# A change to a kernel

A Trainium2 kernel in raw Bass. Each change is traced through the code before it is run; then its result is given, and at the end why.

## The inputs

The reference program's inputs, by name, type and shape:

~~~text
x: float32 [1250, 512]
src: int32 [20000]
dst: int32 [20000]
edge_attr_8: float32 [20000, 8]
edge_type_2: int32 [20000]
edge_weight: float32 [20000]
L0_gnn_weight: float32 [512, 512]
L0_gnn_bias: float32 [512]
L1_gnn_basis1: float32 [30, 512, 512]
L1_gnn_att1: float32 [2, 30]
L1_gnn_gate_w1: float32 [2, 512, 1]
L1_gnn_root1: float32 [512, 512]
L1_gnn_bias1: float32 [512]
L1_gnn_basis2: float32 [30, 512, 512]
L1_gnn_att2: float32 [2, 30]
L1_gnn_gate_w2: float32 [2, 512, 1]
L1_gnn_root2: float32 [512, 512]
L1_gnn_bias2: float32 [512]
L2_gnn_W: float32 [512, 512]
L2_gnn_b: float32 [512]
L3_gnn_Wq: float32 [512, 512]
L3_gnn_bq: float32 [512]
L3_gnn_Wk: float32 [512, 512]
L3_gnn_bk: float32 [512]
L3_gnn_Wv: float32 [512, 512]
L3_gnn_bv: float32 [512]
L3_gnn_Wo: float32 [512, 512]
L3_gnn_bo: float32 [512]
~~~

## The kernel

This version passes the check below. Parts that the changes do not touch are left out, as marked.

~~~python
from contextlib import ExitStack
import concourse.bass as bass
from concourse import mybir
F32 = mybir.dt.float32
# ... lines 5 to 11 stand in the diff
P = 128
NODES = 1250
NT = -(-NODES // P)
NN = NT * P
D = 512
FT = D // P
EDGES = 20000
EC = 125
CH = EDGES // EC
HALF = CH // 2
HEADS = 8
DK = D // HEADS
BASES = 30
BJ = BASES * FT
RELS = 2
EPS = 1e-5
CW = 32
TT = NN // CW
MA = 4
MH = CW * MA
PIECES = [(0, 512), (512, 1024), (1024, NN)]
HOTS = 8
FIXED = 4
MORE = 2
BIG = 1e30
QUADS = 2
RB = 256
NRB = NN // RB
STEPS = QUADS * NRB * NT
MSCALE = 64.0
LAST = NODES - (NT - 1) * P
REAL = [(0, 512), (512, 1024), (1024, NODES)]
MIXES = P // 4
BC = 8
GC = 2
BATCHES = CH // BC
BSCALE = 32768.0
DUMP = NN * NN
BIASES = ["b0", "bias1", "bias2", "b2", "bv", "bo"]
ZF = 40
ZS = 1
ZE = 3
ZB = 24
ZK = 8
M0 = 8
def gnn_resnorm(nc, a, out):
    ctx = ExitStack()
    with ctx:
        def sb(name, shape, dt):
            return ctx.enter_context(nc.sbuf_tensor(name, shape, dt))
        def sem(name):
            return ctx.enter_context(nc.semaphore(name))
        def dram(name, shape, dt):
# ... lines 65 to 71 stand in the diff
        X = XX[:, 0:NT * D].rearrange("p (k f) -> p k f", k=NT)
        XT = XX[:, NT * D:].rearrange("p (f n) -> p f n", f=FT)
        R1 = sb("R1", [P, 2 * NT * NN], F16)
        R2 = sb("R2", [P, NT * NN], F32)
        R3 = sb("R3", [P, RELS * FT * NN], F32)
        W = sb("W", [P, 3, FT, D], F32)
        ident = sb("ident", [P, P], F32)
        ident16 = sb("ident16", [P, P], F16)
        ones = sb("ones", [P, P], F32)
        ones16 = sb("ones16", [P, P], F16)
        b16 = sb("b16", [P, 2, D], F16)
        attbd = sb("attbd", [P, 2, RELS, FT], F32)
        stat = sb("stat", [P, 16], F32)
        gw16 = sb("gw16", [P, 2, 2, FT, RELS], F16)
        gate = sb("gate", [P, NT, RELS], F32)
        qkb = sb("qkb", [DK, 2, HEADS], F32)
        w_b = W[:, :, :, :].rearrange("p a b c -> p (a b c)")
        r1 = R1[:, :]
        r1f = R1[:, :].bitcast(F32)
        r2 = R2[:, :]
        r3 = R3[:, :]
        CT = R1[:, :].rearrange("p (r k n) -> p r k n", r=2, k=NT)
        A16 = r2.bitcast(F16).rearrange("p (q k n) -> p q k n", q=2, k=NT)
        own = XX[:, :].bitcast(F16).rearrange("p (c m w) -> p c m w", c=CH, m=MA)
        hot = r3[:, 0:HOTS * NN // 2].bitcast(F16).rearrange("p (s r) -> p s r", s=HOTS)
        stage16 = r3[:, HOTS * NN // 2:HOTS * NN // 2 + 4 * NN // 2].bitcast(F16).rearrange("p (s r) -> p s r", s=4)
        assert HOTS * NN // 2 == NT * D and NT * D + FT * D <= RELS * FT * NN
        o = 0
        def in_w(n):
            nonlocal o
            o += n
            assert o <= 3 * FT * D
            return w_b[:, o - n:o]
# ... lines 105 to 111 stand in the diff
        key = r3[:, NT * D + 2 * NN:NT * D + 2 * NN + CH]
        o = 0
        def tmp(n):
            nonlocal o
            o += n
            assert o <= NT * NN
            return r1f[:, o - n:o]
        src_i = tmp(CH).bitcast(I32)
        dst_i = tmp(CH).bitcast(I32)
        typ_i = tmp(CH).bitcast(I32)
        wgt = tmp(CH)
        dcm_i = tmp(2 * EC).bitcast(I32).rearrange("p (g e) -> p g e", g=2)
        dcm = tmp(2 * EC).rearrange("p (g e) -> p g e", g=2)
        ext = tmp(4)
        diag4 = tmp(4 * HALF).rearrange("p (q c) -> p q c", q=4)
        crow = tmp(4 * HALF)
        ramp = tmp(CH)
        inside = tmp(CH)
        cond = tmp(CH)
        val = tmp(CH)
        bound = tmp(2)
        lohi = tmp(2)
        tabi = tmp(3).bitcast(I32)
        upper = tmp(TT)
        attin = tmp(2 * RELS)
        jmask = tmp(FT)
        jp = tmp(2)
        jpi = tmp(2).bitcast(I32)
        visits = tmp(1)
        rowf = tmp(CH)
        parts_i = tmp(CH).bitcast(I32)
        parts = tmp(CH)
        part_col = tmp(CH)
# ... lines 145 to 201 left out
        bsrc_c = tmp2(2 * EC).bitcast(I32).rearrange("p (g e) -> p g e", g=2)
        bdst_c = tmp2(2 * EC).bitcast(I32).rearrange("p (g e) -> p g e", g=2)
        bsrc_t = tmp2(CH).bitcast(I32)
        bdst_t = tmp2(CH).bitcast(I32)
# ... lines 206 to 215 left out
        idx = kept(CH).bitcast(I32)
# ... lines 217 to 220 left out
        first = kept(BC)
# ... lines 222 to 277 left out
        tab_out = sem("tab_out")
        tab_in = sem("tab_in")
# ... lines 280 to 365 left out
        v_done = sem("v_done")
        v_made = sem("v_made")
        mt_done = sem("mt_done")
        nmask_made = sem("nmask_made")
        s_done = sem("s_done")
        s_used = sem("s_used")
        mxk_made = sem("mxk_made")
        mxt_done = sem("mxt_done")
        mx_made = sem("mx_made")
        mx_out = [sem(f"mx_out{q}") for q in range(QUADS)]
        mrow_in = [sem(f"mrow_in{q}") for q in range(QUADS)]
        kone_made = sem("kone_made")
        wo_in = sem("wo_in")
        bias_rd = [sem(f"bias_rd{i}") for i in range(NB)]
        st_done = sem("st_done")
        e_made = sem("e_made")
        p_made = sem("p_made")
        pv_done = sem("pv_done")
        den_read = sem("den_read")
        den_first_read = sem("den_first_read")
        rden_made = sem("rden_made")
        y_read = sem("y_read")
        y_made = sem("y_made")
        yh_made = sem("yh_made")
        yl_made = sem("yl_made")
        woh_made = sem("woh_made")
        wol_made = sem("wol_made")
        p_done = sem("p_done")
        r_made = sem("r_made")
        stats_made = sem("stats_made")
        std4_made = sem("std4_made")
        out_sem = sem("out_sem")
        block = ctx.enter_context(nc.Block())
# ... lines 399 to 419 stand in the diff
        ZRELS = {1: RELS, 2: RELS, 3: 1}
        Z0 = {1: 0, 2: RELS * NT, 3: 2 * RELS * NT}
        NORMS = {0: 0, 2: 1, 3: 2}
        ZBATCH = 8
        def portions(o_, t):
            if o_ < FT - 1 and t < 16:
                piece, at = 3 * (t // 8) + min(t % 8 // 3, 2), t % 8
                part = [at % 3] if at < 6 else [0, 1] if at == 6 else [2]
                return [("q", 6 * (o_ + 1) + piece, n) for n in part]
            if o_ < FT - 1 and t < 19:
                return [("v", 1 + o_, t - 16)]
            if o_ == 2 and t == 19:
                return [("m", 0, 2)]
            if o_ == FT - 1 and t < 18:
                return [("v", FT + t // 3, t % 3)]
            return []
        def group(g):
            o_, r = divmod(g, 6)
            which, p_ = (r % 2, r // 2) if o_ == 0 else (r // 3, r % 3)
            return o_, which, p_
        def finished(o_, t):
            return [(kind, g) for kind, g, n in portions(o_, t) if n == 2]
        def lessened(o_, t):
            return [6 * (o_ + 1) + n for n, at in enumerate((4, 7, 9, 12, 15, 17)) if at == t and o_ < FT - 1]
        turns = [("q", g) for g in range(6)] + [("v", 0)]
        turns += [w for o_ in range(FT) for t in range(2 * NT) for w in finished(o_, t)] + [("m", 1)]
        turn_bank = [4, 5, 6, 7, 4, 5] + [6 + s % 2 for s in range(6, len(turns))]
        def BANK_OF(kind, g):
            return turn_bank[turns.index((kind, g))]
        def TURNED(i):
            return PS[:, 2 * (i % 2):2 * (i % 2) + 2, :].rearrange("p a b -> p (a b)").bitcast(F16)
        def mixes_of(i):
            ends = (M0, M0 + 1, M0 + 4, M0 + 7, M0 + 10, M0 + 13, M0 + 16, M0 + 20, MIXES, MIXES, MIXES)
# ... lines 453 to 461 left out
        ORDER = [(t, q) for q in range(QUADS) for t in range(NB)]
        ORDER += [(t, q) for t in range(NB, NRB * NT - NB) for q in range(QUADS)]
        ORDER += [(t, q) for q in range(QUADS) for t in range(NRB * NT - NB, NRB * NT)]
        LATE = [n for n in range(STEPS - NB, STEPS)]
        def steps_done(rb, q):
            return ORDER.index((rb * NT + NT - 1, q)) + 1
        def PROJECTED(i):
            return 0 if i == NT - 1 else 7
        def width(rb):
            return min(RB, NODES - rb * RB)
        @block.sync
        def _(sp):
            sp.dma_start(dcm_i[0:HALF, :, :], a["dst_c"].rearrange("(g c) e -> c g e", g=2)).then_inc(ends_in, 16)
            sp.dma_start(src_i, a["src_t"]).then_inc(edges_in, 16)
            sp.dma_start(dst_i, a["dst_t"]).then_inc(edges_in, 16)
            sp.dma_start(typ_i, a["type_t"]).then_inc(edges_in, 16)
            sp.dma_start(wgt, a["weight_t"]).then_inc(edges_in, 16)
            for i in range(2):
                sp.dma_start(gw[:, i, :, :], a[f"gate_w{i + 1}_t"].rearrange("p (t r) -> p t r", r=RELS)).then_inc(
                    small_in, 16)
            sp.dma_start(qkb[:, 0, :], a["bq_t"]).then_inc(small_in, 16)
            sp.dma_start(qkb[:, 1, :], a["bk_t"]).then_inc(small_in, 16)
            sp.wait_ge(brow_zero, 1)
            for n, name in enumerate(BIASES):
                sp.dma_start(brow[32 * (n % 4):32 * (n % 4) + 2, n // 4, :],
                             a[name].rearrange("(u n) -> u n", u=1).broadcast_to([2, D])).then_inc(small_in, 16)
            def load_basis(m):
                layer, s = divmod(m, MIXES)
                landed = basis2_in[m % 4] if layer else basis_in[m % 4]
                sp.dma_start(BASIS(m).rearrange("p c n -> p (c n)"), a[f"basis{layer + 1}_s"][s]).then_inc(landed, 16)
            def mixed(m):
                if m % MIXES < MIXES - 4:
# ... lines 494 to 502 stand in the diff
                k, j = divmod(t, 4)
                if t == 8:
                    sp.wait_ge(b16_made, 1)
                if t == 24:
                    sp.wait_ge(w_stored, 64 * M0 // 2)
                if t == TT - 1:
                    sp.wait_ge(sup_kept, 1)
                    load_basis(M0)
                sp.wait_ge(copied, t + 1)
                sp.dma_start(A16[32 * j:32 * j + 32, 0, k, :], stage16[96:128, j, :]).then_inc(stored[j], 16)
                for r in range(RELS):
                    sp.dma_start(CT[32 * j:32 * j + 32, r, k, :], stage16[32 * r:32 * r + 32, j, :]).then_inc(
                        stored[j], 16)
            def weights_in(layer):
                for r in range(RELS):
                    for q in range(2):
                        sp.dma_start(W16[:, r, q, :, :],
                                     w_d[layer][FT * r:FT * (r + 1), :, q, :].rearrange("j p n -> p j n")).then_inc(
                                         w_in[layer], 16)
            def load_whole(n, name):
                sp.dma_start(SPLITS[n][0].rearrange("p t n -> p (t n)"), a[name]).then_inc(late_in[n], 16)
            sp.wait_ge(sup_kept, 2)
            sp.dma_start(X[:, 0:2, :].rearrange("p k f -> p (k f)"), a["x"][:, 0:2 * D]).then_inc(x_in[0], 16)
            load_basis(M0 + 1)
            for j in range(4):
                sp.wait_ge(stored[j], 48 * (NT + 1))
            sp.wait_ge(fixed_up, TT)
            for m in range(M0 + 2, M0 + 4):
                load_basis(m)
            sp.dma_start(X[:, 2:NT, :].rearrange("p k f -> p (k f)"), a["x"][:, 2 * D:]).then_inc(x_in[1], 16)
            for m in range(M0, MIXES):
                mixed(m)
# ... lines 535 to 615 left out
        def _(pool):
            pool.memset(brow, 0.0).then_inc(brow_zero, 1)
            pool.iota(iota16, [[1, NN]], base=0, channel_multiplier=0,
                      allow_small_or_imprecise_dtypes=True).then_inc(const, 1)
            pool.iota(pidx[:, :], [[0, 1]], base=0, channel_multiplier=1,
                      allow_small_or_imprecise_dtypes=True).then_inc(const, 1)
            pool.iota(jpi[:, 0:1], [[0, 1]], base=0, channel_multiplier=1).then_inc(const, 1)
# ... lines 623 to 629 left out
            for m in (ident, ident16):
                pool.affine_select(out=m[:, :], in_=m[:, :], compare_op=ALU.not_equal, fill=1.0,
                                   base=0, pattern=[[-1, P]], channel_multiplier=1).then_inc(const, 1)
            pool.affine_select(out=upper, in_=upper, compare_op=ALU.is_ge, fill=0.0,
                               base=0, pattern=[[1, TT]], channel_multiplier=-1).then_inc(const, 1)
# ... lines 635 to 663 left out
            pool.iota(bramp, [[-1, GC * EC]], base=GC * EC, channel_multiplier=0,
                      allow_small_or_imprecise_dtypes=True).then_inc(bramp_made, 1)
            pool.wait_ge(zero_out, 16 * ZF)
            for b in range(BATCHES):
# ... lines 668 to 671 left out
                for c in range(b * BC, (b + 1) * BC):
                    if c and c % GC == 0:
                        pool.wait_ge(scattered, 16 * c)
                    pool.indirect_dma_start(bias_d, bass.IndirectOffsetOnAxis(ap=idx[:, c:c + 1], axis=0),
                                            attr[:, c, :], None, bounds_check=DUMP + GC * P - 1, oob_is_err=True,
                                            compute_op=ALU.add).then_inc(scattered, 16)
# ... lines 678 to 680 left out
        def _(dve):
            V = nc.vector
            chain = [0]
            def step(ins):
                chain[0] += 1
                ins.then_inc(vs, 1)
                dve.wait_ge(vs, chain[0])
# ... lines 688 to 691 left out
            step(V.tensor_scalar(jpi[:, 1:2], jpi[:, 0:1], FT - 1, None, ALU.bitwise_and))
# ... lines 693 to 703 left out
            step(V.tensor_scalar(flat(base[0:EC, :, :]), iota16[0:EC, 0:TT], float(NN), None, ALU.mult))
            V.tensor_scalar(bound[0:TT, 0:1], pidx[0:TT, :], float(CW), None, ALU.mult)
            step(V.tensor_scalar(bound[0:TT, 1:2], pidx[0:TT, :], float(CW), float(CW - 1), ALU.mult, ALU.add))
            step(V.tensor_scalar(ramp[0:TT, :], iota16[0:TT, 0:CH], -1.0, float(CH), ALU.mult, ALU.add))
            dve.wait_ge(ext_t, 1)
            step(V.tensor_copy(crow[0:TT, :], mm_out(0, 4 * HALF, TT)))
            step(V.tensor_scalar(inside[0:TT, :], crow[0:TT, 0:CH], bound[0:TT, 1:2], None, ALU.is_le))
            step(V.scalar_tensor_tensor(cond[0:TT, :], crow[0:TT, CH:2 * CH], bound[0:TT, 0:1], inside[0:TT, :],
                                        ALU.is_ge, ALU.mult))
            step(V.tensor_tensor(val[0:TT, :], cond[0:TT, :], ramp[0:TT, :], ALU.mult))
            step(V.tensor_reduce(lohi[0:TT, 0:1], val[0:TT, :], AX.X, ALU.max))
            step(V.tensor_scalar(lohi[0:TT, 0:1], lohi[0:TT, 0:1], -1.0, float(CH), ALU.mult, ALU.add))
            step(V.tensor_scalar(lohi[0:TT, 0:1], lohi[0:TT, 0:1], float(CH - FIXED - 1), None, ALU.min))
            step(V.tensor_scalar(ramp[0:TT, :], iota16[0:TT, 0:CH], 1.0, None, ALU.add))
            step(V.tensor_tensor(val[0:TT, :], cond[0:TT, :], ramp[0:TT, :], ALU.mult))
            step(V.tensor_reduce(lohi[0:TT, 1:2], val[0:TT, :], AX.X, ALU.max))
            step(V.scalar_tensor_tensor(lohi[0:TT, 1:2], lohi[0:TT, 0:1], float(FIXED + 1), lohi[0:TT, 1:2], ALU.add, ALU.max))
            V.scalar_tensor_tensor(visits[0:TT, :], lohi[0:TT, 1:2], -float(FIXED), lohi[0:TT, 0:1], ALU.add,
                                   ALU.subtract).then_inc(ready, 1)
            dve.wait_ge(edges_in, 64)
            step(V.tensor_copy(rowf[0:EC, :], src_i[0:EC, :]))
            step(V.tensor_copy(part_col[0:EC, :], dst_i[0:EC, :]))
            step(V.tensor_scalar(parts_i[0:EC, :], part_col[0:EC, :], 1.0 / CW, None, ALU.mult))
            step(V.tensor_copy(parts[0:EC, :], parts_i[0:EC, :]))
            step(V.scalar_tensor_tensor(part_col[0:EC, :], parts[0:EC, :], -float(CW), part_col[0:EC, :], ALU.mult,
                                        ALU.add))
            for test, by in ((ALU.is_lt, -1.0), (ALU.is_ge, 1.0)):
                edge = 0.0 if by < 0 else float(CW)
                step(V.tensor_scalar(over[0:EC, :], part_col[0:EC, :], edge, by, test, ALU.mult))
                step(V.tensor_tensor(parts[0:EC, :], parts[0:EC, :], over[0:EC, :], ALU.add))
                step(V.scalar_tensor_tensor(part_col[0:EC, :], over[0:EC, :], -float(CW), part_col[0:EC, :], ALU.mult,
                                            ALU.add))
            step(V.scalar_tensor_tensor(key[0:EC, :], parts[0:EC, :], float(NN), rowf[0:EC, :], ALU.mult, ALU.add))
            V.tensor_scalar(valA[0:EC, :, 0], typ_i[0:EC, :], 0, None, ALU.is_equal)
            V.tensor_scalar(valA[0:EC, :, 1], typ_i[0:EC, :], 0, None, ALU.not_equal)
# ... lines 739 to 745 stand in the diff
            step(V.tensor_tensor(eq[0:EC, :, :],
                                 part_col[0:EC, :].rearrange("p (c u) -> p c u", u=1).broadcast_to([EC, CH, CW]),
                                 iota16[0:EC, 0:CW].rearrange("p (u w) -> p u w", u=1).broadcast_to([EC, CH, CW]),
                                 ALU.is_equal))
            V.tensor_copy(rowf[0:EC, 0:1], rowf[0:EC, 0:1]).then_inc(ready, 1)
            V.tensor_tensor(own[0:EC, 0:CH, :, :],
                            eq[0:EC, 0:CH, :].rearrange("p c (u w) -> p c u w", u=1).broadcast_to(
                                [EC, CH, MA, CW]),
                            valA[0:EC, 0:CH, :].rearrange("p c (m u) -> p c m u", u=1).broadcast_to(
                                [EC, CH, MA, CW]), ALU.mult).then_inc(own_made, 1)
            dve.wait_ge(zero_out, 16 * ZS)
            dve.wait_ge(sup_done, NT)
# ... lines 758 to 788 stand in the diff
            step(V.tensor_copy(gw16[:, 0, :, :, :], gw))
            V.tensor_tensor(gw16[:, 1, :, :, :], gw, gw16[:, 0, :, :, :], ALU.subtract)
            step(V.tensor_reduce(lowrow, ident[:, :].rearrange("p (g u) -> p g u", u=32)[:, :, 1], AX.X, ALU.add))
            step(V.tensor_scalar(lowrow, lowrow, -1.0, None, ALU.mult))
            step(V.tensor_copy(b16[:, :, :], brow))
            V.scalar_tensor_tensor(b16[:, :, :], b16[:, :, :], lowrow, brow, ALU.mult, ALU.add).then_inc(b16_made, 1)
            with dve.Fori(1, NT) as t4:
                windows(t4)
            dve.wait_ge(built, TT + 1)
            V.tensor_copy(SUP[:, 0, :, :].rearrange("p k f -> p (k f)"),
                          w_b[:, 0:NT * D // 2].bitcast(F16)).then_inc(sup_kept, 1)
            dve.wait_ge(built, TT + 2)
            V.tensor_copy(SUP[:, 1, 0:6, :].rearrange("p k f -> p (k f)"),
                          w_b[:, NT * D // 2:(NT + 6) * D // 2].bitcast(F16))
            V.tensor_copy(SUP[:, 1, 6:NT, :].rearrange("p k f -> p (k f)"),
                          r3[:, NT * D + 3 * NN + CH:NT * D + 3 * NN + CH + 4 * D // 2].bitcast(F16)).then_inc(sup_kept, 1)
            def turned_low(n, i):
                dve.wait_ge(xth_made, (n - 1) * NT + i + 1)
                V.tensor_tensor(XT16[:, 1, :, i * P:(i + 1) * P],
                                PS[:, 6 + i % 2, :].rearrange("p (a b) -> p a b", a=FT),
                                XT16[:, 0, :, i * P:(i + 1) * P], ALU.subtract).then_inc(xt_made, 1)
            def mixed_low(m):
                h = m % 2
                dve.wait_ge(wh_made, m + 1)
                V.tensor_tensor(WST(m)[:, h, 1, :], mm_out(MIXED(m), D), WST(m)[:, h, 0, :],
                                ALU.subtract).then_inc(wl_made, 1)
            def split_low(n):
                src, slot = SPLITS[n]
                dve.wait_ge(w16h_made, n + 1)
                V.tensor_tensor(W16[:, slot, 1, :, :], src, W16[:, slot, 0, :, :], ALU.subtract).then_inc(w16_made, 1)
            def norm(s, i):
                dve.wait_ge(o_done, s * NT + i + 1)
                z = mm_out(SUM_BANK(s, i), D)
                x = X[:, i, :]
                if s == 3:
                    V.scalar_tensor_tensor(x, z, dis[:, i:i + 1], x, ALU.mult, ALU.add).then_inc(o_used, 1)
                else:
                    V.tensor_tensor(x, z, x, ALU.add).then_inc(o_used, 1)
# ... lines 827 to 851 left out
            for k in range(1, NT):
                z_low(1, k)
                if k == 4:
# ... lines 855 to 857 left out
                    V.scalar_tensor_tensor(bdf[0:HALF, :, :], bdf[0:HALF, :, :], float(NN), bsf[0:HALF, :, :],
                                           ALU.mult, ALU.add).then_inc(keyc_made, 1)
                    V.tensor_copy(bkey[0:EC, :], bdst_t[0:EC, :])
                    step(V.tensor_copy(btf[0:EC, :], bsrc_t[0:EC, :]))
                    V.scalar_tensor_tensor(bkey[0:EC, :], bkey[0:EC, :], float(NN), btf[0:EC, :],
                                           ALU.mult, ALU.add).then_inc(bkey_made, 1)
                if k == 5:
                    V.tensor_reduce(bmax[0:EC, :], attr[0:EC, :, :].rearrange("p c h -> p h c"), AX.X,
                                    ALU.max).then_inc(bmax_made, 1)
                    for e in range(GC):
                        V.tensor_scalar(own_ramp[:, e:e + 1], pidx, -1.0, float((GC - e) * EC), ALU.mult, ALU.add)
                    for e in range(GC):
                        ins = V.tensor_scalar(own_dump[:, e:e + 1], pidx, float(DUMP + e * P), None, ALU.add)
# ... lines 871 to 885 left out
            def matched(b, lows=()):
# ... lines 887 to 905 left out
                step(V.tensor_reduce(first[0:EC, :], BMW[0:EC, :, :], AX.X, ALU.max))
# ... lines 907 to 910 left out
                V.tensor_tensor(notrep[0:EC, :].rearrange("p (g i) -> p g i", i=GC),
                                first[0:EC, :].rearrange("p (g i) -> p g i", i=GC),
# ... lines 913 to 919 left out
                step(V.tensor_tensor(idx[0:EC, cs], moved[0:EC, :], bkey[0:EC, cs], ALU.add))
                low()
            def summed_low(b):
                cs = slice(b * BC, (b + 1) * BC)
                dve.wait_ge(bsh_made, b + 1)
                V.tensor_tensor(attr[0:EC, cs, :],
                                PS[0:EC, GATHERED(b), 0:16 * BC].rearrange("p (c m) -> p c m", c=BC)[:, :, HEADS:],
                                attr[0:EC, cs, :], ALU.add).then_inc(bsl_made, 1)
# ... lines 928 to 940 left out
            def summed_counts(i):
                dve.wait_ge(o_done, 2 * NT + i + 1)
                cols = slice(i * P, (i + 1) * P)
                step(V.tensor_tensor(CT[:, 0, :, cols], CT[:, 0, :, cols], CT[:, 1, :, cols], ALU.add))
                blk = CT[:, 0, i, cols]
                V.tensor_tensor(blk, blk, ident16[:, :], ALU.add).then_inc(csum_made, 1)
# ... lines 947 to 982 left out
            def row_max(idx):
# ... lines 984 to 986 left out
                V.tensor_tensor_reduce(out=junk[:, 0:NODES],
                                       in0=PS[:, b0:b0 + 3, :].rearrange("p a b -> p (a b)")[:, 0:NODES],
                                       in1=nmask[:, i, 0:NODES], scale=1.0, scalar=-3e38, op0=ALU.add, op1=ALU.max,
# ... lines 990 to 1034 left out
            def inverted(rb, q, half):
                lo, hi = half * RB // 2, min((half + 1) * RB // 2, width(rb))
                if (rb, q) != (NRB - 1, 0):
                    dve.wait_ge(den_read, rb + 1)
                V.reciprocal(rden[:, q, lo:hi], rden[:, q, lo:hi]).then_inc(rden_made, 1)
# ... lines 1040 to 1055 left out
            def residual(i):
                dve.wait_ge(p_done, i + 1)
                V.tensor_tensor(X[:, i, :], mm_out(PROJECTED(i), D), X[:, i, :], ALU.add).then_inc(r_made, 1)
# ... lines 1059 to 1061 left out
            def inverses(k, lo, hi):
                dve.wait_ge(std4_made, k + 1)
                step(V.reciprocal(rstds[:, lo:hi], rstds[:, lo:hi]))
            def normalised(lo, hi):
                for i in range(lo, hi):
# ... lines 1067 to 1101 left out
        def _(act):
# ... lines 1103 to 1105 left out
            for i in range(2):
                lo, hi = i * NT // 2, (i + 1) * NT // 2
                act.dma_start(XTP[:, lo:hi, :, :].rearrange("p k f n -> p (k f n)"),
                              a["xt"][:, lo * D:hi * D]).then_inc(xtp_in[i], 16)
# ... lines 1110 to 1120 left out
                                   scale=attin[0:BJ, i:i + 1])
            ins.then_inc(attbd_made, 1)
            def mix_stored(g):
                layer, s = 2 * g // MIXES, 2 * g % MIXES
                act.wait_ge(wl_made, 2 * g + 2)
                for c in range(4):
                    dst = w_d[layer].rearrange("j (s c) q n -> c j s q n", c=4)
                    act.dma_start(dst[c, :, s:s + 2, :, :],
                                  WST(2 * g)[32 * c:32 * c + RELS * FT, :, :, :]).then_inc(w_stored, 16)
            def first_high(i):
                act.wait_ge(sup_done, i + 1)
                S.activation(SUPS[0][i], mm_out(6 + i % 2, D), ACT.Copy).then_inc(suph_made, 1)
            def first_low(i):
                act.wait_ge(sup_less, i + 1)
                S.activation(SUPS[1][i], mm_out(6 + i % 2, D), ACT.Copy).then_inc(sup_made, 1)
            def first_mix_high(m):
                if m % 2 == 0 and m >= 4:
                    act.wait_ge(w_stored, 64 * (m // 2 - 1))
                act.wait_ge(w_done, m + 1)
                S.activation(WST(m)[:, m % 2, 0, :], mm_out(MIXED(m), D), ACT.Copy).then_inc(wh_made, 1)
            def first_mix_low(m):
                act.wait_ge(w_less, m + 1)
                S.activation(WST(m)[:, m % 2, 1, :], mm_out(MIXED(m), D), ACT.Copy).then_inc(wl_made, 1)
                if m % 2:
                    mix_stored(m // 2)
            for i in range(NT + 1):
                if i < NT:
                    first_high(i)
                if i >= 1:
                    first_low(i - 1)
                if i >= 2:
                    if i - 2 < M0:
                        first_mix_high(i - 2)
# ... lines 1154 to 1160 stand in the diff
                    act.wait_ge(built, t4 * 4 + (j + 3))
                    act.wait_ge(stored[j], t4 * 48 + 48)
                    banks = PS[:, 3 * (j % 2):3 * (j % 2) + 3, :].rearrange("p a b -> p (a b)")
                    S.activation(stage16[:, j, :], banks[:, 0:NN], ACT.Copy).then_inc(copied, 1)
                    act.wait_ge(fixed_up, t4 * 4 + (j + 1))
                    S.activation(flat(A16[32 * j:32 * j + 32, 1, bass.ds(t4, 1), :]), banks[96:128, 0:NN],
                                 ACT.Copy).then_inc(evicted, 1)
            def transposed(n, i):
                act.wait_ge(xt_done, (n - 1) * NT + i + 1)
                S.activation(XT16[:, 0, :, i * P:(i + 1) * P],
                             PS[:, 6 + i % 2, :].rearrange("p (a b) -> p a b", a=FT), ACT.Copy).then_inc(xth_made, 1)
            def mixed_high(m):
                g, h = m // 2, m % 2
                if h == 0 and m % MIXES >= 4:
                    act.wait_ge(w_stored, 64 * (g - 1))
                act.wait_ge(w_done, m + 1)
                S.activation(WST(m)[:, h, 0, :], mm_out(MIXED(m), D), ACT.Copy).then_inc(wh_made, 1)
                if h == 0 and m % MIXES and m != M0:
                    mix_stored(g - 1)
            def split_high(n):
                src, slot = SPLITS[n]
                act.wait_ge(late_in[n], 16)
                if n == 1:
                    act.wait_ge(o_done, 2 * NT)
                elif n in (2, 3):
                    act.wait_ge(zz_done, Z0[3])
                elif n == 4:
                    act.wait_ge(o_done, 3 * NT)
                elif n == 5:
                    act.wait_ge(zz_done, Z0[3] + NT)
                S.activation(W16[:, slot, 0, :, :], src, ACT.Copy).then_inc(w16h_made, 1)
            def deviation(s, i):
                act.wait_ge(var_made, NORMS[s] * NT + i + 1)
                S.activation(std, mv[:, 1:2], ACT.Sqrt, bias=eps).then_inc(std_made, 1)
            def gates_opened(layer, lo, hi):
# ... lines 1196 to 1198 left out
                S.activation(gate[:, lo:hi, :].rearrange("p a b -> p (a b)"), PS[:, 3, RELS * lo:RELS * hi],
                             ACT.Sigmoid).then_inc(gate_made, 1)
                act.wait_ge(gate_made, 2 * layer + 1 + (lo > 0))
# ... lines 1202 to 1280 left out
            def high_part(g):
                o_, which, p_ = group(g)
                lo, hi = PIECES[p_]
                act.wait_ge(q_done, g + 1)
                for e in range(2):
                    h = 2 * o_ + e
                    ins = S.activation((QHH, KHL)[which][0:DK, h, lo:hi],
                                       PS[DK * e:DK * (e + 1), BANK_OF("q", g), 0:hi - lo],
                                       ACT.Identity, bias=qkb[:, which, h:h + 1])
                ins.then_inc(qkh_made, 1)
            def low_part(g):
                o_, which, p_ = group(g)
                lo, hi = PIECES[p_]
                act.wait_ge(ql_done, g + 1)
                for e in range(2):
                    h = 2 * o_ + e
                    low = KHL[DK:P, h, lo:hi] if which else QL[0:DK, h, lo:hi]
                    ins = S.activation(low, PS[DK * e:DK * (e + 1), BANK_OF("q", g), 0:hi - lo], ACT.Identity,
# ... lines 1299 to 1357 left out
            def deviations(k, lo, hi):
                act.wait_ge(stats_made, hi)
                S.activation(rstds[:, lo:hi], mvs[:, lo:hi, 1], ACT.Sqrt, bias=eps).then_inc(std4_made, 1)
# ... lines 1361 to 1365 left out
        def _(pe):
# ... lines 1367 to 1369 left out
            T.matmul(mm_out(0, 4 * HALF, TT), ones[0:HALF, 0:TT], diag4[0:HALF, :, :].rearrange("p a b -> p (a b)"),
# ... lines 1371 to 1385 left out
                pe.wait_ge(wh_made, m + 1)
                T.matmul(mm_out(MIXED(m), D), minus16[:, :], WST(m)[:, m % 2, 0, :], start=False, stop=True,
                         skip_group_check=True).then_inc(w_less, 1)
            def first_support(i):
                if i % (NT // 2) == 0:
                    pe.wait_ge(xtp_in[i // (NT // 2)], 16)
                if i >= 2:
                    pe.wait_ge(sup_made, i - 1)
                for f in range(FT):
                    ins = T.matmul(mm_out(6 + i % 2, D), XTP[:, i, f, :], W0P[:, f, :], start=f == 0, stop=f == FT - 1)
                ins.then_inc(sup_done, 1)
            def first_less(i):
                pe.wait_ge(suph_made, i + 1)
                T.matmul(mm_out(6 + i % 2, D), minus16[:, :], SUPS[0][i], start=False, stop=True,
                         skip_group_check=True).then_inc(sup_less, 1)
            pe.wait_ge(w0_in, 16)
            pe.wait_ge(minus_made, 1)
            for i in range(NT + 1):
                if i < NT:
                    first_support(i)
                if i == 1:
                    pe.wait_ge(ready, 2)
                    T.matmul(mm_out(3, 1, TT), upper[0:TT, :], visits[0:TT, :], start=True, stop=True).then_inc(ext_t, 1)
                if i >= 1:
                    first_less(i - 1)
                if i == 2:
                    pe.wait_ge(attbd_made, 1)
                    pe.wait_ge(ps_zero, 1)
                if i >= 2:
                    if i - 2 < M0:
                        mix(i - 2)
                    if i >= 3:
                        first_mix_less(i - 3)
# ... lines 1419 to 1425 stand in the diff
                    ins = T.matmul(mm_out(3 * (j % 2) + b, p1 - p0), fix16[:, :], stage16[:, j, p0:p1], start=False,
# ... lines 1427 to 1436 stand in the diff
                                       own[0:EC, bass.ds(c, 1), :, :].rearrange("p c m w -> p (c m w)"),
                                       hots(p0, p1), start=first, stop=True, skip_group_check=True)
                    return ins
                def fixed(m):
                    pe.wait_ge(hot_made, t4 * 16 + (FIXED * j + m + 1))
# ... lines 1442 to 1468 stand in the diff
                else:
                    pe.wait_ge(x_made, {1: 0, 3: 1, 4: 2}[n] * NT + i + 1)
                if (n - 1) * NT + i >= 2:
                    pe.wait_ge(xt_made, (n - 1) * NT + i - 1)
                for f in range(FT):
                    src = HT[:, f * P:(f + 1) * P] if n == 2 else X[:, i, f * P:(f + 1) * P]
                    ins = T.transpose(PS[:, 6 + i % 2, f * P:(f + 1) * P], src, ident[:, :])
                ins.then_inc(xt_done, 1)
            def gates(layer, i):
                pe.wait_ge(xt_made, NT * layer + i + 1)
                if i == 0 and layer:
                    pe.wait_ge(gate_made, 2)
                if i == ZBATCH:
                    pe.wait_ge(gate_made, 2 * layer + 1)
                for n, (p, q) in enumerate(THREE):
                    for f in range(FT):
                        ins = T.matmul(PS[:, 3, RELS * i:RELS * (i + 1)], XT16[:, p, f, i * P:(i + 1) * P],
                                       gw16[:, q, layer, f, :], start=n == 0 and f == 0, stop=n == 2 and f == FT - 1)
                ins.then_inc(gate_done, 1)
            def z_tile(s, k):
                pe.wait_ge(xt_made, (s - 1) * NT + k + 1)
                for r in range(ZRELS[s]):
                    zi = Z0[s] + k * ZRELS[s] + r
                    if zi >= 2:
                        pe.wait_ge(zl_made, zi - 1)
                    terms = [(XT16[:, p, f, k * P:(k + 1) * P], W16[:, r, q, f, :]) for p, q in THREE
                             for f in range(FT)]
                    if s == 3:
                        bias, one = bias_at(3)
                        terms.append((one, bias))
                    for n, (lhs, rhs) in enumerate(terms):
                        ins = T.matmul(mm_out(zi % 2, D), lhs, rhs, start=n == 0, stop=n == len(terms) - 1)
                    ins.then_inc(zz_done, 1)
            def last_rows(n):
                if n == 0:
# ... lines 1504 to 1507 left out
                    pe.wait_ge(evicted, TT - 2)
                if n == NT - 1:
                    fix(NT - 1, 3)
                    pe.wait_ge(evicted, TT + 1)
                if n == 2 * (NT - 1):
                    pe.wait_ge(sup_kept, 2)
                if n == 3 * (NT - 1) + 1:
                    pe.wait_ge(evicted, TT + 2)
                    for k in range(4):
                        pe.wait_ge(stored[k], 48 * (NT + 1))
            def out_tile(s, i, mixes=()):
# ... lines 1519 to 1526 left out
                if s == 0:
                    terms = [(A16[:, p, k, rows], SUP[:, q, k, :]) for p, q in THREE for k in range(NT - 1)]
                    terms.append((one, bias))
# ... lines 1530 to 1532 left out
                else:
                    terms = [(XT16[:, p, f, rows], W16[:, 2, q, f, :]) for p, q in THREE for f in range(FT)]
                    terms.append((one, bias))
# ... lines 1536 to 1639 left out
            def queries_keys(g, n):
                o_, which, p_ = group(g)
                lo, hi = PIECES[p_]
# ... lines 1643 to 1649 left out
                for f in range(FT):
                    ins = T.matmul(mm_out(BANK_OF("q", g), hi - lo), W16[:, 1 + which, q, f, o_ * P:(o_ + 1) * P],
                                   XT16[:, p, f, lo:hi], start=n == 0 and f == 0, stop=n == 2 and f == FT - 1)
# ... lines 1653 to 1657 left out
            def less_high(g):
                o_, which, p_ = group(g)
                lo, hi = PIECES[p_]
                pe.wait_ge(qkh_made, g + 1)
                for e in range(2):
                    ins = T.matmul(PS[DK * e:DK * (e + 1), BANK_OF("q", g), 0:hi - lo], negative,
                                   (QHH, KHL)[which][0:DK, 2 * o_ + e, lo:hi], start=False, stop=True,
# ... lines 1665 to 1683 left out
            def max_scores(idx):
# ... lines 1685 to 1692 left out
                for b, (lo, hi) in enumerate(REAL):
                    queries, keys = lower if (idx + b) % 2 else upper
                    ins = T.matmul(mm_out(3 * (idx % 2) + b, hi - lo), queries, keys[:, lo:hi], start=True, stop=True)
# ... lines 1696 to 1742 left out
            def scores(n):
# ... lines 1744 to 1753 left out
                for i in range(4):
                    h = 4 * q + i
                    for k, (key, query) in enumerate(((KHL, QHH), (KH, QL))):
                        ins = T.matmul(PS[:, 2 * (n % 2) + i // 2, (i % 2) * RB:(i % 2) * RB + w],
                                       key[:, h, j * P:(j + 1) * P], query[:, h, cols], start=k == 0, stop=k == 1)
# ... lines 1759 to 1885 left out
~~~

## The check

Each version is built for the chip and then run in the instruction-level simulator with its race detector on. The run must end, and the outputs must be finite and agree with the reference within bounds. A version can fail by a data race, a semaphore race, a deadlock, NaN or inf, wrong values, a read of memory that it has not written, or a refusal by the build. The simulator fills memory that was never written with NaN and refuses most reads of bytes that still belong to an earlier tile.

## Change 1, to the kernel above

~~~diff
--- before.py
+++ after.py
@@ -5,7 +5,6 @@
 F16 = mybir.dt.float16
 BF16 = mybir.dt.bfloat16
 I32 = mybir.dt.int32
-I16 = mybir.dt.int16
 ALU = mybir.AluOpType
 ACT = mybir.ActivationFunctionType
 AX = mybir.AxisListType
@@ -65,7 +64,7 @@
             return nc.dram_tensor(name, shape, dt, kind="Internal").ap()
         bias_d = dram("bias_d", (DUMP + GC * P, HEADS), F32)
         w_d = [dram(f"w_d{i}", (RELS * FT, P, 2, D), F16) for i in range(2)]
-        tab_d = dram("tab_d", (1, TT), I16)
+        tab_d = dram("tab_d", (1, TT), I32)
         key_d = dram("key_d", (1, EDGES), F32)
         max_d = dram("max_d", (QUADS, NT * 4, P), F16)
         XX = sb("XX", [P, NT * D + FT * NN], F32)
@@ -105,7 +104,7 @@
         o = 8 * D
         base = in_w(TT).rearrange("p (t u) -> p t u", u=4)
         iota16 = in_w(NN // 2).bitcast(F16)
-        tab = in_w(TT // 2)[0:1, :].bitcast(I32)
+        tab = in_w(TT + 2)[0:1, :].bitcast(I32)
         fix16 = in_w(P // 2).bitcast(F16)
         zero = r3[:, NT * D + 2 * NN + CH:NT * D + 3 * NN + CH]
         more = zero.bitcast(F16).rearrange("p (s r) -> p s r", s=MORE)
@@ -399,21 +398,19 @@
         def within(v, least, most):
             return nc.s_assert_within(v, least, most,
                                       skip_runtime_bounds_check_because="made on the chip from chunk numbers")
-        def tile_ranges(eng, t4, regs):
-            ap = tab[:, bass.ds(t4 * 2, 2)]
-            _, vals = nc.values_load_multi_w_load_instructions(ap, engines=(eng.engine,), min_val=-2 ** 31,
-                                                                max_val=2 ** 31 - 1)
-            ranges = []
-            for j in range(4):
-                part = []
-                for bit in (8, 0):
-                    reg = regs[len(part) + 2 * j]
-                    eng.reg_alu(reg, vals[j // 2], bit + 16 * (j % 2), ALU.logical_shift_right)
-                    eng.reg_alu(reg, reg, 255, ALU.bitwise_and)
-                    part.append(reg)
-                ranges.append((eng.snap(part[0], min_val=0, max_val=CH - FIXED - 1),
-                               eng.snap(part[1], min_val=1, max_val=CH)))
-            return ranges
+        def range_registers(eng):
+            return [[eng.alloc_register(f"{n}_{s}") for n in ("first", "begin", "end", "word")] for s in range(2)]
+        def load_range(eng, regs, n):
+            first, begin, end, word = regs
+            eng.reg_load(word, tab[:, bass.ds(n, 1)])
+            eng.reg_alu(first, word, 8, ALU.logical_shift_right)
+            eng.reg_alu(end, word, 255, ALU.bitwise_and)
+            eng.reg_add(end, end, first)
+            eng.reg_add(begin, first, FIXED)
+        def range_of(eng, regs):
+            first, begin, end, _ = regs
+            return (eng.snap(first, min_val=0, max_val=CH - FIXED - 1), eng.snap(begin, min_val=FIXED, max_val=CH - 1),
+                    eng.snap(end, min_val=FIXED + 1, max_val=CH))
         def flat(ap):
             return ap.rearrange("p a b -> p (a b)")
         THREE = [(0, 0), (1, 0), (0, 1)]
@@ -494,9 +491,10 @@
                     sp.wait_ge(w_done, m + 1)
                     load_basis(m + 4)
             sp.wait_ge(tab_out, 1)
-            sp.dma_start(tab_d[0, :].rearrange("(t k) -> t k", k=1), tabi[0:TT, 0:1].bitcast(I16)[:, 0:1]).then_inc(tab_out, 16)
+            sp.dma_start(tab_d[0, :].rearrange("(t k) -> t k", k=1), tabi[0:TT, 0:1]).then_inc(tab_out, 16)
             sp.wait_ge(tab_out, 17)
-            sp.dma_start(tab.bitcast(I16), tab_d).then_inc(tab_in, 16)
+            sp.dma_start(tab[:, 0:TT], tab_d).then_inc(tab_in, 16)
+            sp.dma_start(tab[:, TT:TT + 1], tab_d[:, 0:1]).then_inc(tab_in, 16)
             for m in range(M0 - 4):
                 mixed(m)
             for t in range(TT):
@@ -739,7 +737,8 @@
             step(V.tensor_copy(valA[0:EC, :, 3], wgt[0:EC, :]))
             step(V.tensor_tensor(valA[0:EC, :, 2], wgt[0:EC, :], valA[0:EC, :, 3], ALU.subtract))
             V.tensor_copy(tabi[0:TT, 0:1], lohi[0:TT, 0:1])
-            step(V.tensor_copy(tabi[0:TT, 1:2], visits[0:TT, :]))
+            step(V.tensor_scalar(bound[0:TT, 0:1], visits[0:TT, :], float(FIXED), None, ALU.add))
+            step(V.tensor_copy(tabi[0:TT, 1:2], bound[0:TT, 0:1]))
             step(V.tensor_scalar(tabi[0:TT, 0:1], tabi[0:TT, 0:1], 8, None, ALU.logical_shift_left))
             step(V.tensor_tensor(tabi[0:TT, 0:1], tabi[0:TT, 0:1], tabi[0:TT, 1:2], ALU.bitwise_or))
             V.tensor_copy(inside[0:TT, 0:1], visits[0:TT, :]).then_inc(tab_out, 1)
@@ -758,31 +757,31 @@
             dve.wait_ge(wl_made, M0)
             V.memset(PS[:, 2, NODES - 2 * D:NN - 2 * D], 0.0)
             V.memset(PS[:, 5, NODES - 2 * D:NN - 2 * D], 0.0).then_inc(pad_zero, 1)
-            dve.wait_ge(tab_in, 16)
+            dve.wait_ge(tab_in, 32)
             visited = dve.alloc_register("visited")
-            range_regs = [dve.alloc_register(f"range_{i}") for i in range(8)]
+            ranges = range_registers(dve)
             dve.reg_mov(visited, 0)
-            def make(rng, t4, j):
-                lo, count = rng
+            load_range(dve, ranges[0], 0)
+            def make(t4, j):
+                lo, begin, end = range_of(dve, ranges[j % 2])
                 def fixed(m):
                     V.tensor_scalar(hot[0:EC, FIXED * (j % 2) + m, 0:NODES], iota16[0:EC, 0:NODES], base[0:EC, bass.ds(t4, 1), j],
                                     key[0:EC, bass.ds(lo + m, 1)], ALU.add, ALU.is_equal).then_inc(hot_made, 1)
                 dve.wait_ge(built, t4 * 4 + (j + 1))
                 fixed(0)
-                with dve.Fori(0, count) as n:
+                with dve.Fori(begin, end) as c:
                     v = dve.snap(visited, min_val=0, max_val=TT * CH)
                     dve.wait_ge(more_used, v + 1)
                     V.tensor_scalar(flat(more[0:EC, bass.ds(v & (MORE - 1), 1), 0:NODES]), iota16[0:EC, 0:NODES],
-                                    base[0:EC, bass.ds(t4, 1), j],
-                                    key[0:EC, bass.ds(within(lo + FIXED + n, FIXED, CH - 1), 1)], ALU.add,
+                                    base[0:EC, bass.ds(t4, 1), j], key[0:EC, bass.ds(c, 1)], ALU.add,
                                     ALU.is_equal).then_inc(more_made, 1)
                     dve.reg_add(visited, visited, 1)
+                load_range(dve, ranges[(j + 1) % 2], t4 * 4 + (j + 1))
                 for m in range(1, FIXED):
                     fixed(m)
             def windows(t4):
-                rngs = tile_ranges(dve, t4, range_regs)
                 for j in range(4):
-                    make(rngs[j], t4, j)
+                    make(t4, j)
             with dve.Fori(0, 1) as t4:
                 windows(t4)
             dve.wait_ge(small_in, 16 * SMALL_LOADS)
@@ -1154,7 +1153,7 @@
                     if i >= 3:
                         first_mix_low(i - 3)
             assert M0 == NT - 2
-            act.wait_ge(tab_in, 16)
+            act.wait_ge(tab_in, 32)
             act.wait_ge(pad_zero, 1)
             with act.Fori(0, NT) as t4:
                 for j in range(4):
@@ -1419,7 +1418,7 @@
             pe.wait_ge(wl_made, M0)
             pe.sem_inc(more_used, MORE)
             pe.sem_inc(built, 2)
-            pe.wait_ge(tab_in, 16)
+            pe.wait_ge(tab_in, 32)
             def fix(t4, j):
                 pe.wait_ge(copied, t4 * 4 + (j + 1))
                 for b, (p0, p1) in enumerate(REAL):
@@ -1427,10 +1426,11 @@
                                    stop=True, skip_group_check=True)
                 ins.then_inc(fixed_up, 1)
             visited = pe.alloc_register("visited")
-            range_regs = [pe.alloc_register(f"range_{i}") for i in range(8)]
+            ranges = range_registers(pe)
             pe.reg_mov(visited, 0)
-            def build(rng, j, t4, first):
-                lo, count = rng
+            load_range(pe, ranges[0], 0)
+            def build(j, t4, first):
+                lo, begin, end = range_of(pe, ranges[j % 2])
                 def visit(c, hots, first):
                     for b, (p0, p1) in enumerate(REAL):
                         ins = T.matmul(mm_out(3 * (j % 2) + b, p1 - p0),
@@ -1442,27 +1442,28 @@
                     return visit(lo + m, lambda p0, p1: hot[0:EC, FIXED * (j % 2) + m, p0:p1], m == 0)
                 pe.wait_ge(evicted, t4 * 4 + (j + 1))
                 fixed(0)
-                with pe.Fori(0, count) as n:
+                with pe.Fori(begin, end) as c:
                     v = pe.snap(visited, min_val=0, max_val=TT * CH)
                     pe.wait_ge(more_made, v + 1)
-                    visit(within(lo + FIXED + n, FIXED, CH - 1),
-                          lambda p0, p1: flat(more[0:EC, bass.ds(v & (MORE - 1), 1), p0:p1]),
+                    visit(c, lambda p0, p1: flat(more[0:EC, bass.ds(v & (MORE - 1), 1), p0:p1]),
                           False).then_inc(more_used, 1)
                     pe.reg_add(visited, visited, 1)
                 if j:
                     fix(t4, j - 1)
                 elif not first:
                     fix(t4 - 1, 3)
-                for m in range(1, FIXED):
+                fixed(1)
+                fixed(2)
+                load_range(pe, ranges[(j + 1) % 2], t4 * 4 + (j + 1))
+                for m in range(3, FIXED):
                     ins = fixed(m)
                 ins.then_inc(built, 1)
             pe.wait_ge(own_made, 1)
             pe.wait_ge(fix_made, 1)
             for lo, hi in ((0, 1), (1, NT)):
                 with pe.Fori(lo, hi) as t4:
-                    rngs = tile_ranges(pe, t4, range_regs)
                     for j in range(4):
-                        build(rngs[j], j, t4, lo == 0)
+                        build(j, t4, lo == 0)
             def turn(n, i):
                 if n == 2:
                     pe.wait_ge(h_made, i + 1)
~~~

### Trace

1. Hunks in order.
 - `I16` is removed.
 - `tab_d` becomes (1, 40) I32.
 - `tab` grows from 20 to 42 words of W, and `fix16` moves up behind it.
 - `tile_ranges` is replaced by `range_registers`, `load_range` and `range_of`.
 - SP stores 4-byte words and makes two loads on `tab_in`.
 - DVE packs `visits + FIXED`, using `bound[:, 0:1]`.
 - The DVE, ACT and PE waits on `tab_in` go from 16 to 32.
 - The DVE `make` and PE `build` loops run over `(begin, end)` and load the next range inside the body.

2. Constants: NN = 1280, TT = 40, CH = 160, NT = 10, FIXED = 4, EC = 125.

3. Space in W. `o` starts at 4096 words. `base` adds 40 (4136), `iota16` adds 640 (4776), `tab` adds 42 (4818) and `fix16` adds 64 (4882). The assert allows 3·4·512 = 6144. The visible copies out of `w_b` stop at (10+6)·512/2 = 4096 words, below `base`. All new offsets are whole words, so the fp16 view stays aligned. This closes on `assert o <= 3 * FT * D`. Whether an unseen view has a fixed offset between words 4860 and 4882 is not printed.

4. Packing. `visits` = max(hi, lo+5) − 4 − lo, so visits + 4 = max(hi, lo+5) − lo. It lies between 5 and 160 and fits the mask 255. `lo` is clamped to 155 by `float(CH - FIXED - 1), None, ALU.min`, so the word is at most 155·256 + 160 = 39840, which is exact in int32. A window with no edge gets lo = min(160, 155) = 155 and end = 160, one extra visit, as before.

5. Is the reuse of `bound[0:TT, 0:1]` safe? Its old value was last read by the `cond` instruction, which is inside `step`, many steps earlier. The new write is stepped, then `step(V.tensor_copy(tabi[0:TT, 1:2], bound[0:TT, 0:1]))` reads it. `visits` has no `vs` increment, but it precedes more than a dozen stepped instructions on the same in-order engine. PE also reads `visits`, and nothing new writes it. The unstepped `tensor_copy(tabi[0:TT, 0:1], lohi...)` is followed by two stepped instructions before the shift reads column 0. VectorE is a strict FIFO, and the Trainium skill's vector page says a semaphore or an intervening operation removes the stale read; here both are present.

6. Store. `tabi[0:TT, 0:1]` is [40,1] I32 and the target is [40,1] I32, so no cast is asked of SP's hardware descriptor path. `tab_out` goes to 1 from DVE and 17 from the store. The loads start only after `sp.wait_ge(tab_out, 17)`, which orders the DRAM read after the write.

7. Loads. The first writes words 0..39 and the second writes word 40 from `tab_d[:, 0:1]`. They are disjoint and both are I32. They share `tab_in`, and the DMA page of the Trainium skill warns that a partial count on a shared semaphore proves nothing. Every printed wait asks for 32, the full sum of both, so no partial count can meet it. Word 41 is never written; is it read?

8. Indices. DVE loads n = 0 before the loops. In body t4, j it loads t4·4 + j + 1. The first trips load 1, 2, 3, 4; at t4 = 4 it loads 17..20; the last trip, t4 = 9, j = 3, loads 40. Word 40 was written by the second DMA, so word 41 is untouched and word 40 is not NaN or uninitialised. PE follows the same sequence through its two loops.

9. Parity. Index n goes to set n % 2, since t4·4 is even and `(j + 1) % 2` is used. At j = 3 set 0 is filled, and the next j = 0 reads set 0. This holds across the boundary from DVE's `Fori(0, 1)` to `Fori(1, NT)`, and across PE's two ranges. `lo` of set j % 2 is still needed after the load, by `fixed(1..3)` on DVE and by `fixed(3)` on PE. The load writes the other set only, so even if a snap aliases its register the value is intact.

10. Loop bounds. Old chunks were lo + 4 + n for n < count; new c runs from lo + 4 to lo + 4 + count − 1. Example: lo = 10, hi = 18 gives count 4, word 10<<8 | 8, end = 18, begin = 14, c = 14..17; the old loop gave 14..17. At the maximum, first 155, begin 159, end 160, c = 159, inside `key` and `own`. At least one trip always occurs. The snap ranges 0..155, 4..159 and 5..160 match. `Fori` with a register start is a form not otherwise printed; nothing printed forbids it.

11. Semaphores in the loops. DVE issues `fixed(0)`, the extra visits, then `fixed(1..3)`: 4 `hot_made` per window. PE waits for `t4 * 16 + (FIXED * j + m + 1)`, unchanged. `more_used` starts at 2 and `more_made` counts visits; both engines take identical counts from the same words. PE runs `fixed(1)`, `fixed(2)`, a load, then `fixed(3)` whose `ins` increments `built`. With `range(3, FIXED)` = {3}, `ins` is defined. No wait was dropped with the removed lines other than the replaced `tab_in` waits.

12. Can `tab` be overwritten before the late read? DVE's last read precedes its own `sup_kept` increments. PE's read of word 40 is before its 40th `built` increment, and `sup_kept` 2 waits for `built` 42, which is 2 + 40. `sup_kept` 1 needs only 41, and then SP issues `load_basis(M0)`, possibly while PE has word 40 still to load. Does `BASIS(M0)` cover `tab`? Its definition is left out. `fix16`, directly above `tab`, is read by PE in `fix(NT-1, 3)` even later, and the words freed at that point are 0..2559. No printed line shows an overlap. Even the value of word 40 is never used for a visit.

13. Registers. Each engine allocates 8 range registers as before plus `visited`, and the values from the old multi-load disappear. PE waits on `tab_in` before its first `load_range`, as does DVE.

14. Weighing. No certain fault emerges. The riskiest new access is the prefetch of `tab` word 40 in the last window; the DMA to `tab[:, TT:TT + 1]` with `wait_ge(tab_in, 32)` closes it as initialised. Residual risk lies in the unseen `BASIS` placement and in the register-start `Fori`. The forecast is that the version passes.

Verdict before the run: it passes the check (chance of passing: 84 in 100).

### Result

The version passed the check. It also gave the right result on a Trainium2 chip.

## Why change 1 passed

A near version failed with a semaphore race:

~~~text
SemaphoreRace: Activation (I-3978) waits for semaphore $106 tab_in >= 16, which can be met by SP (I-71) (incremented it to 16) and also by SP (I-72) (incremented it to 32): on hardware the wait may pass after either.
~~~

From that version to this one:

~~~diff
--- before.py
+++ after.py
@@ -1154,5 +1154,5 @@
                         first_mix_low(i - 3)
             assert M0 == NT - 2
-            act.wait_ge(tab_in, 16)
+            act.wait_ge(tab_in, 32)
             act.wait_ge(pad_zero, 1)
             with act.Fori(0, NT) as t4:
~~~

The change splits the load of `tab` in two. The second copy, into `tab[:, TT:TT + 1]`, fills word 40, which the last window prefetches at `t4 * 4 + (j + 1)` = 9·4 + 4 = 40. Both copies add 16 to `tab_in`, and nothing orders one before the other. A wait for 16 is therefore ambiguous.

The easiest slip is to leave one of the three waiting engines at the old count. The near version did so with `act.wait_ge(tab_in, 16)`. Its message says that the Activation wait "can be met by SP (I-71)" and also by SP (I-72). These are likely the table copy and the one-word copy. The only line that differs is `act.wait_ge(tab_in, 32)`. Since 32 is the sum of both increments, only the completion of both can meet it. DVE and PE already asked for 32.

The checker judges the wait itself: no printed ACT line reads `tab`. The message states the rule. The Trainium skill's DMA page gives the physical ground: two DMAs in flight on one semaphore can fill a count together before either has fully landed. Whether 16 on ACT would harm a chip is not run. The printed version's right result on the chip is a separate observation.

The trace in hindsight. Step 7 decided it: it added the two increments and required 32 at every wait, and step 1 had listed ACT among the three. Step 8 showed why the second copy is needed, since the last index is 40.

The result settles two open doubts for this version: `Fori` with a register start in step 10 was accepted and ran, and the unseen views feared in steps 3 and 12 raised no fault. Those two steps leaned on left-out definitions, notably `BASIS`. The trace named no second fault.

To carry over. When one DMA is split into two that increment the same semaphore, and nothing orders the second increment after the first or after the wait, raise the wait to the full sum on every engine that waits for it, even on an engine that does not appear to read the loaded bytes.
